# A change to a kernel

A Trainium2 kernel in raw Bass. Each change is traced through the code before it is run; then its result is given, and at the end why.

## The inputs

From the reference program:

~~~python
kernel_name = 'mk_perceiver_d1_seqx_r4_670a15'
~~~

The reference program's inputs, by name, type and shape:

~~~text
x: float32 [4, 256, 256]
ctx_1024: float32 [4, 4096, 256]
L0_xattn_w1_w: float32 [256, 256]
L0_xattn_w1_b: float32 [256]
L0_xattn_w2_w: float32 [256, 512]
L0_xattn_w2_b: float32 [256]
L0_attn_q_w: float32 [256, 256]
L0_attn_q_b: float32 [256]
L0_attn_k_w: float32 [256, 256]
L0_attn_k_b: float32 [256]
L0_attn_v_w: float32 [256, 256]
L0_attn_v_b: float32 [256]
L0_attn_o_w: float32 [256, 256]
L0_attn_o_b: float32 [256]
L0_ffn_gate_w: float32 [8, 256]
L0_ffn_wg: float32 [8, 1024, 256]
L0_ffn_wu: float32 [8, 1024, 256]
L0_ffn_wd: float32 [8, 256, 1024]
~~~

## The kernel

This version passes the check below. Parts that the changes do not touch are left out, as marked.

~~~python
import concourse.bass as bass
from concourse import mybir
from contextlib import ExitStack
F32 = mybir.dt.float32
I32 = mybir.dt.int32
ALU = mybir.AluOpType
ACT = mybir.ActivationFunctionType
X_AXIS = mybir.AxisListType.X
P = 128
BATCH, NTOK, D = 4, 256, 256
KEYS = 4096
TOK = BATCH * NTOK
TILES = TOK // P
TPB = NTOK // P
DC = D // P
KT = KEYS // P
BANK = 512
TPG = BANK // P
# ... lines 19 to 27 stand in the diff
NMAT = 3
MATGROUPS = MAT // BANK
SLOT_TILES = (TOK * TOPK + E * (P - 1)) // P
SLOTS = SLOT_TILES * P
EPS = 1e-5
LOWEST = -3.0e38
MASKED = -1.0e30
FIRST = 1
EPB = E // BATCH
def perceiver(nc, x, ctx, w1_w, w1_b, w2_w, w2_b, q_w, q_b, k_w, k_b, v_w, v_b, o_w, o_b,
              gate_w, wg, wu, wd, out):
    stack = ExitStack()
    with stack:
        def sb(name, cols, dt=F32):
            return stack.enter_context(nc.sbuf_tensor(name, [P, cols], dt))
        def sem(name):
            return stack.enter_context(nc.semaphore(name))
        wt_dram = nc.dram_tensor("turned_weights", [E, P, NMAT * MAT], F32).ap()
        xg_dram = nc.dram_tensor("rows_by_expert", [SLOTS, D], F32).ap()
        yg_dram = nc.dram_tensor("results_by_expert", [SLOTS, D], F32).ap()
        region_a = sb("region_a", 2 * KT * D)
        region_s = sb("region_s", TPB * KEYS)
        region_w = sb("region_w", 4 * MAT)
        def cut(region, widths):
            at, parts = 0, []
            for w in widths:
                parts.append(region[:, at:at + w])
                at += w
            assert at <= region.shape[1], (at, region.shape)
            return parts
        ctx_sb = [region_a[:, n * KT * D:(n + 1) * KT * D].rearrange("p (t d) -> p t d", t=KT) for n in range(2)]
        scores = [region_s[:, n * KEYS:(n + 1) * KEYS] for n in range(TPB)]
        w_nat0, w_nat1, w_turn0, w_turn1 = cut(region_w, [MAT] * 4)
        w_nat, w_turn = [w_nat0, w_nat1], [w_turn0, w_turn1]
        xn_f, xnT_f, w1_nat, w2_nat, q_nat, k_nat, v_nat, o_nat = cut(
# ... lines 63 to 83 stand in the diff
        x3n = x3n_f.rearrange("p (t d) -> p t d", t=TILES)
        x3nT = x3nT_f.rearrange("p (c n) -> p c n", c=DC)
        silu, hid = [silu0, silu1], [hid0, hid1]
        xg0, xg1, xgT0, xgT1, hidT0, hidT1, yt0, yt1 = cut(
            region_w, [D] * 2 + [DC * P] * 2 + [INNER] * 2 + [D] * 2)
        xg, xgT, hidT, yt = [xg0, xg1], [xgT0, xgT1], [hidT0, hidT1], [yt0, yt1]
        y_f = region_a[:, 0:2 * TILES * D]
# ... lines 91 to 93 left out
        bfT_t = sb("bfT", DC * TOK)
        bfT = bfT_t[:, :].rearrange("p (c n) -> p c n", c=DC)
        bf_st = [sb(f"bf_batch{n}", DC * NTOK)[:, :].rearrange("p (c n) -> p c n", c=DC) for n in range(2)]
        ctxT_t = sb("ctxT", 2 * DC * BANK)
        ctxT = ctxT_t[:, :].rearrange("p (r c n) -> p r c n", r=2, c=DC)
        pT_t = sb("probsT", 4 * BANK)
# ... lines 100 to 118 stand in the diff
        eps_c = sb("eps", 1)
        bn = sb("ln_stats", TILES * 6)[:, :].rearrange("p (t s) -> p t s", t=TILES)
# ... lines 121 to 125 left out
        lpart = sb("piece_sums", TPB * PIECES)[:, :].rearrange("p (t c) -> p t c", t=TPB)
        lsum = sb("sums", TPB)
# ... lines 128 to 136 stand in the diff
        lower_i = sb("lower_i", E * E)[:, :].rearrange("p (e f) -> p e f", e=E)
        place = sb("place", TILES * E)[:, :].rearrange("p (t e) -> p t e", t=TILES)
# ... lines 139 to 148 left out
        before = sb("counts_before", TILES * E)[:, :].rearrange("p (t e) -> p t e", t=TILES)
# ... lines 150 to 158 left out
        psum = stack.enter_context(nc.psum_tensor("psum", [P, 8 * BANK], F32))
        bank = [psum[:, n * BANK:(n + 1) * BANK] for n in range(8)]
        consts = sem("consts")
        pool_step = sem("pool_step")
        x_loaded, small_loaded = sem("x_loaded"), sem("small_loaded")
        zero_stored = sem("zero_stored")
        ctx_loaded = [[sem(f"ctx_loaded{n}_{q}") for q in range(4)] for n in range(2)]
        w_loaded = [sem(f"w_loaded{n}") for n in range(2)]
        w_stored = [sem(f"w_stored{n}") for n in range(2)]
        dve_step = sem("dve_step")
        var_ready, sd_ready, xn_ready = sem("var_ready"), sem("sd_ready"), sem("xn_ready")
        setup_done, setup_act, setup_dve = sem("setup_done"), sem("setup_act"), sem("setup_dve")
# ... lines 171 to 173 left out
        scores_done, scores_out = sem("scores_done"), sem("scores_out")
        max_ready, exp_done = sem("max_ready"), sem("exp_done")
        probs_turned, probsT_ready, pv_done = sem("probs_turned"), sem("probsT_ready"), sem("pv_done")
        w_turned, w_out = sem("w_turned"), sem("w_out")
# ... lines 178 to 190 stand in the diff
        slots_ready = sem("slots_ready")
        scattered = sem("scattered")
# ... lines 193 to 198 left out
        hid_turned, hidT_ready = sem("hid_turned"), sem("hidT_ready")
        y_done, y_ready = sem("y_done"), sem("y_ready")
# ... lines 201 to 208 stand in the diff
                 (k_nat.rearrange("p (c n) -> p c n", c=DC), k_w.rearrange("(c p) n -> p c n", p=P)),
                 (v_nat.rearrange("p (c n) -> p c n", c=DC), v_w.rearrange("(c p) n -> p c n", p=P)),
                 (o_nat.rearrange("p (c n) -> p c n", c=DC), o_w.rearrange("(c p) n -> p c n", p=P)),
                 (b1c[:, :], w1_b.rearrange("(c p) -> p c", p=P)),
                 (b2r[:, :], w2_b.rearrange("(a n) -> a n", a=1).broadcast_to([P, D])),
                 (vbr[:, :], v_b.rearrange("(a n) -> a n", a=1).broadcast_to([P, D])),
                 (obr[:, :], o_b.rearrange("(a n) -> a n", a=1).broadcast_to([P, D])),
# ... lines 216 to 231 stand in the diff
            def load_ctx(b, i, n):
                src = ctx[bass.ds(b, 1)].rearrange("a (p t) d -> p (a t) d", p=P)
                for q in range(4):
                    t = slice(q * KT // 4, (q + 1) * KT // 4)
                    sp.dma_start(ctx_sb[n][:, t, :], src[:, t, :]).then_inc(ctx_loaded[n][q], 16)
            def load_piece(b, k):
                e = b * EPB + k // NMAT
                m = k % NMAT
                if k >= 2:
                    sp.wait_ge(w_turned, b * (EPB * NMAT * MATGROUPS) + (k - 1) * MATGROUPS + FIRST)
                else:
                    sp.wait_ge(w_turned, b * (EPB * NMAT * MATGROUPS) + FIRST)
                if m < 2:
                    src = (wg, wu)[m][bass.ds(e, 1)].rearrange("a (c p) n -> p (a c) n", p=P)
                    dst = w_nat[k % 2].rearrange("p (c n) -> p c n", c=IC)
                else:
                    src = wd[bass.ds(e, 1)].rearrange("a (c p) n -> p (a c) n", p=P)
                    dst = w_nat[k % 2].rearrange("p (c n) -> p c n", c=DC)
# ... lines 250 to 279 left out
            def load_tile(j, n, waits):
# ... lines 281 to 284 left out
                rows = wt_dram[bass.ds(e, 1), :, :].rearrange("a p n -> p (a n)")
# ... lines 286 to 297 left out
            for t in range(TILES):
                sp.wait_ge(out_ready, t + 1)
                sp.dma_start(out.rearrange("b (t p) d -> p (b t) d", p=P)[:, t, :], x3n[:, t, :]).then_inc(out_stored, 16)
            sp.wait_ge(out_stored, 16 * TILES)
        @block.gpsimd
        def _(pool):
# ... lines 304 to 319 stand in the diff
                                    pattern=[[1, P]], channel_multiplier=-1).then_inc(consts, 1)
            nc.gpsimd.affine_select(out=lower_i, in_=lower_i, compare_op=ALU.is_gt, fill=0.0, base=0,
                                    pattern=[[1, E], [-1, E]], channel_multiplier=0).then_inc(consts, 1)
            nc.gpsimd.iota(steps[:, :], pattern=[[P, E]], base=0, channel_multiplier=0,
# ... lines 324 to 337 stand in the diff
            pool.wait_ge(setup_act, 11)
            with pool.Fori(0, BATCH // 2) as i:
                pool.wait_ge(scores_done, i * (2 * TPB * CHUNKS) + FIRST)
# ... lines 341 to 357 stand in the diff
                for n in range(TOPK):
                    pool.indirect_dma_start(
                        out=xg_dram, out_offset=bass.IndirectOffsetOnAxis(ap=slot[n][:, t:t + 1], axis=0),
                        in_=x3n[:, t, :], in_offset=None).then_inc(scattered, 16)
            pool.wait_ge(y_stored[0], 16 * ((SLOT_TILES + 1) // 2) + FIRST)
            pool.wait_ge(y_stored[1], 16 * (SLOT_TILES // 2) + FIRST)
            for t in range(TILES):
                for n in range(TOPK):
                    pool.indirect_dma_start(
                        out=y_of[:, n, t, :], out_offset=None,
                        in_=yg_dram, in_offset=bass.IndirectOffsetOnAxis(ap=slot[n][:, t:t + 1], axis=0)).then_inc(gathered[t], 16)
        @block.scalar
        def _(act):
# ... lines 371 to 373 left out
            def copy(dst, src):
                return nc.scalar.activation(dst, src, ACT.Copy)
# ... lines 376 to 379 left out
            for s in range(4):
                act.wait_ge(setup_done, s + 1)
                copy(xnT[:, s // 2, (s % 2) * BANK:(s % 2 + 1) * BANK], bank[s]).then_inc(setup_act, 1)
            act.wait_ge(setup_done, 5)
            copy(w1T, bank[4].rearrange("p (c n) -> p c n", c=DC)).then_inc(setup_act, 1)
            for s in range(2):
                act.wait_ge(setup_done, 6 + s)
                copy(w2T[:, 2 * s:2 * s + 2, :], bank[5 + s].rearrange("p (c n) -> p c n", c=2)).then_inc(setup_act, 1)
            act.wait_ge(b1_scaled, 1)
            for s in range(4):
                act.wait_ge(setup_done, 8 + s)
# ... lines 391 to 406 stand in the diff
                        act.wait_ge(ctx_turned, b * (CHUNKS * DC) + (ch * DC + c + 1))
                        if c == 0:
                            act.wait_ge(scores_done, b * (CHUNKS * TPB) + max(ch - 1, 0) * TPB + FIRST)
                        copy(ctxT[:, ch % 2, c, :], bank[c]).then_inc(ctxT_ready, 1)
                for t in range(TPB):
                    act.wait_ge(max_ready, b * TPB + t + 1)
                    if t == 0:
                        act.wait_ge(o_ready, b * TPB + FIRST)
                    for k in range(PIECES):
                        part = scores[t][:, k * (KEYS // PIECES):(k + 1) * (KEYS // PIECES)]
# ... lines 417 to 463 stand in the diff
                copy(x3nT[:, s // 2, (s % 2) * BANK:(s % 2 + 1) * BANK], bank[s]).then_inc(p3_act, 1)
            act.wait_ge(lm_ready, 1)
            nc.scalar.activation(ex, ex, ACT.Exp).then_inc(gate_exp, 1)
            def tile_silu(j, n):
                for half in range(2):
                    act.wait_ge(g_done, j * 2 + half + 1)
                    if half == 0 and j is not 0:
                        act.wait_ge(hid_ready, j)
                    nc.scalar.activation(silu[n][:, half * BANK:(half + 1) * BANK], bank[half], ACT.Silu).then_inc(silu_ready, 1)
            def tile_hidT(j, n):
                for half in range(2):
                    act.wait_ge(hid_turned, j * 2 + half + 1)
# ... lines 476 to 488 left out
        def _(dve):
            step = [0]
            def then(ins):
                step[0] += 1
                ins.then_inc(dve_step, 1)
                dve.wait_ge(dve_step, step[0])
# ... lines 495 to 518 left out
            with dve.Fori(0, BATCH) as b:
# ... lines 520 to 525 left out
                for ch in range(CHUNKS):
                    for t in range(TPB):
                        dve.wait_ge(scores_done, b * (CHUNKS * TPB) + (ch * TPB + t + 1) + FIRST)
                        nc.vector.tensor_scalar(scores[t][:, ch * BANK:(ch + 1) * BANK], bank[2 + t], 1.0, LOWEST, ALU.mult, ALU.max,
                                                accum_out=cmax[:, t, ch:ch + 1]).then_inc(scores_out, 1)
# ... lines 531 to 556 left out
                for t in range(TPB):
                    dve.wait_ge(o_turned, b * TPB + t + 1)
                    nc.vector.tensor_copy(oT[:, t], bank[7][:, t * D:(t + 1) * D].rearrange("p (c n) -> p c n", c=DC)).then_inc(oT_ready, 1)
                dve.wait_ge(fused_done, b + 1)
                part = xr[:, bass.ds(b * TPB, TPB), :]
                nc.vector.tensor_tensor(part, part, bank[6].rearrange("p (t d) -> p t d", t=TPB), ALU.add).then_inc(x1_ready, 1)
                assert mine[0] == PER
            step[0] += BATCH * PER
# ... lines 565 to 631 stand in the diff
            then(nc.vector.tensor_copy(lo, bank[4][:, 0:TILES * E].rearrange("p (t e) -> p t e", t=TILES)))
            for t in range(TILES):
                other = lo[:, t, :].rearrange("p (a f) -> p a f", a=1).broadcast_to([P, E, E])
                own = lo[:, t, :].rearrange("p (e a) -> p e a", a=1).broadcast_to([P, E, E])
                nc.vector.tensor_tensor(above[:, t], other, own, ALU.is_gt)
                last = nc.vector.tensor_tensor(ties[:, t], other, own, ALU.is_equal)
            then(last)
            flat = "p t e f -> p t (e f)"
# ... lines 640 to 723 left out
        def _(pe):
            def turn(dst, src):
                return nc.tensor.transpose(dst, src, ident[0:src.shape[0], 0:src.shape[0]])
            def turn_tiles(src, s):
                c, half = s // 2, s % 2
                for k in range(TPG):
                    last = turn(bank[s][:, k * P:(k + 1) * P], src[:, half * TPG + k, c * P:(c + 1) * P])
                return last
# ... lines 732 to 767 left out
            with pe.Fori(0, BATCH // 2) as i:
                for n in range(2):
# ... lines 770 to 843 left out
                    for t in range(TPB):
                        pe.wait_ge(oT_ready, b * TPB + t + 1 + FIRST)
# ... lines 846 to 849 left out
            pe.wait_ge(x1_ready, BATCH + FIRST)
            pe.wait_ge(w_out, BATCH * WGR + FIRST)
            for s in range(4):
                if s < 2:
# ... lines 854 to 936 stand in the diff
                if s < 2:
                    pe.wait_ge(xn_ready, 2 * TILES + TPG * (s + 1))
                turn_tiles(x3n, s).then_inc(p3_done, 1)
# ... lines 940 to 946 left out
            rows = chosen.rearrange("p t e -> p (t e)")
# ... lines 948 to 957 left out
            def tile_up(j, n, arrived):
                pe.wait_ge(up_loaded[n], arrived)
                pe.wait_ge(xgT_ready, j + 1)
                for m, done in enumerate((g_done, u_done)):
                    for half in range(2):
# ... lines 963 to 967 left out
                        for c in range(DC):
                            at = m * MAT + c * INNER + half * BANK
# ... lines 970 to 972 left out
            def tile_down(j, n, arrived):
# ... lines 974 to 977 left out
                for half in range(2):
                    for k in range(TPG):
                        at = (half * TPG + k) * P
# ... lines 981 to 1023 left out
~~~

## The check

Each version is built for the chip and then run in the instruction-level simulator with its race detector on. The run must end, and the outputs must be finite and agree with the reference within bounds. A version can fail by a data race, a semaphore race, a deadlock, NaN or inf, wrong values, a read of memory that it has not written, or a refusal by the build. The simulator fills memory that was never written with NaN and refuses most reads of bytes that still belong to an earlier tile. The race detector takes semaphore waits and drains, with what follows from them, as order. Queue order serves between TensorE's matmuls and transposes, except in the row-tile case below; on another engine it does not order a compute instruction's write after an earlier compute instruction's read, whatever the distance. It also counts as data races, when nothing orders them, two engines on one PSUM bank and 32-partition quadrant, reads included; two matmuls from different row tiles of one tiling mode into one bank and quadrant; and two Pool instructions in which different Q7 cores both read or both write the same 16 partitions, the cores being counted from each operand's start partition. A wait on an engine's compute instruction covers its earlier compute instructions. Most reads of SBUF or PSUM bytes last written under another tensor's name are refused, padding included.

## Change 1, to the kernel above

~~~diff
--- before.py
+++ after.py
@@ -19,9 +19,12 @@
 CHUNKS = KEYS // BANK
 PIECES = 4
 HEADS, DH, WIN = 16, 16, 64
-SPAN = P + WIN
-HC = 4
-PADTOK = WIN + NTOK
+HPC = P // DH
+SEEN = [P, P + WIN]
+KEY0 = [0, P - WIN]
+UNITS = [(t, hc) for t in range(2) for hc in range(DC)]
+GROUPS = [HPC * (t + 1) // 4 for t, _ in UNITS]
+GROUP0 = [sum(GROUPS[:u]) for u in range(len(UNITS))]
 E, INNER, TOPK = 8, 1024, 2
 IC = INNER // P
 MAT = D * INNER // P
@@ -63,21 +66,15 @@
             region_s, [TILES * D, DC * TOK, DC * D, DC * 2 * D, DC * D, DC * D, DC * D, DC * D])
         xn = xn_f.rearrange("p (t d) -> p t d", t=TILES)
         xnT = xnT_f.rearrange("p (c n) -> p c n", c=DC)
-        qT_f, kT_f, va_f, vb_f, x2nT_f = cut(
-            region_a, [HC * TOK, HC * BATCH * PADTOK, TILES * D, TILES * D, DC * BATCH * PADTOK])
-        qT = qT_f.rearrange("p (c n) -> p c n", c=HC)
-        kT = kT_f.rearrange("p (c b n) -> p c b n", c=HC, b=BATCH)
-        v_first = va_f.rearrange("p (t d) -> p t d", t=TILES)
-        v_last = vb_f.rearrange("p (t d) -> p t d", t=TILES)
-        x2nT = x2nT_f.rearrange("p (c b n) -> p c b n", c=DC, b=BATCH)
-        x2n_f, sl0, sl1, heads_f = cut(region_s, [TILES * D, HEADS // 2 * SPAN, HEADS // 2 * SPAN, TILES * D])
-        x2n = x2n_f.rearrange("p (t d) -> p t d", t=TILES)
-        local = [s.rearrange("p (j c k) -> p j c k", j=4, c=2) for s in (sl0, sl1)]
-        heads = heads_f.rearrange("p (t d) -> p t d", t=TILES)
-        headsT_f, q_st0, q_st1, k_st0, k_st1 = cut(region_w, [DC * TOK, HC * P, HC * P, HC * SPAN, HC * SPAN])
+        qT_f, kT_f, v_f, x2nT_f, sl0, sl1, sl2, sl3 = cut(region_a, [DC * TOK] * 4 + [HPC * P] * 2 + [HPC * NTOK] * 2)
+        qT, kT, x2nT = [r.rearrange("p (c n) -> p c n", c=DC) for r in (qT_f, kT_f, x2nT_f)]
+        v_tok = v_f.rearrange("p (t d) -> p t d", t=TILES)
+        local = [s.rearrange("p (h k) -> p h k", h=HPC) for s in (sl0, sl1, sl2, sl3)]
+        x2n = cut(region_s, [TILES * D])[0].rearrange("p (t d) -> p t d", t=TILES)
+        headsT_f, q_own0, q_own1, v_own_f = cut(region_w, [DC * TOK, HPC * P, HPC * P, TPB * DC * HPC * P])
         headsT = headsT_f.rearrange("p (c n) -> p c n", c=DC)
-        q_st = [s.rearrange("p (c n) -> p c n", c=HC) for s in (q_st0, q_st1)]
-        k_st = [s.rearrange("p (c n) -> p c n", c=HC) for s in (k_st0, k_st1)]
+        q_own = [s.rearrange("p (h n) -> p h n", h=HPC) for s in (q_own0, q_own1)]
+        v_own = v_own_f.rearrange("p (t c h n) -> p t c h n", t=TPB, c=DC, h=HPC)
         w_up = [region_a[:, n * 2 * MAT:(n + 1) * 2 * MAT] for n in range(2)]
         w_down = [region_a[:, (4 + n) * MAT:(5 + n) * MAT] for n in range(2)]
         x3n_f, x3nT_f, silu0, silu1, hid0, hid1 = cut(region_s, [TILES * D, DC * TOK] + [INNER] * 4)
@@ -100,19 +97,20 @@
         pT = pT_t[:, :].rearrange("p (r k n) -> p r k n", r=4, k=TPG)
         w1T = sb("w1T", DC * D)[:, :].rearrange("p (c n) -> p c n", c=DC)
         w2T = sb("w2T", 2 * DC * D)[:, :].rearrange("p (c n) -> p c n", c=2 * DC)
-        qwT = sb("qwT", DC * HC * P)[:, :].rearrange("p (c n) -> p c n", c=DC)
-        kwT = sb("kwT", DC * HC * P)[:, :].rearrange("p (c n) -> p c n", c=DC)
+        qwT = sb("qwT", DC * D)[:, :].rearrange("p (c n) -> p c n", c=DC)
+        kwT = sb("kwT", DC * D)[:, :].rearrange("p (c n) -> p c n", c=DC)
         vwT = sb("vwT", DC * D)[:, :].rearrange("p (c n) -> p c n", c=DC)
         owT = sb("owT", DC * D)[:, :].rearrange("p (c n) -> p c n", c=DC)
         gwT = sb("gwT", DC * E)[:, :].rearrange("p (c e) -> p c e", c=DC)
         ident = sb("ident", P)
         zeros = sb("zeros", D)
-        mask = sb("mask", TPB * SPAN)[:, :].rearrange("p (t k) -> p t k", t=TPB)
+        mask = [sb(f"mask{t}", SEEN[t]) for t in range(TPB)]
+        head_rows = sb("head_rows", HPC)
         earlier = sb("earlier", P)
         ones = sb("ones", P)
         b1c = sb("b1_cols", DC)
-        qbc = sb("qb_cols", HC)
-        kbc = sb("kb_cols", HC)
+        qbc = sb("qb_cols", DC)
+        kbc = sb("kb_cols", DC)
         b2r = sb("b2_rows", D)
         vbr = sb("vb_rows", D)
         obr = sb("ob_rows", D)
@@ -128,9 +126,9 @@
         linv = sb("inv_sums", TPB)
         o_sb = sb("cross_out", TPB * D)[:, :].rearrange("p (t d) -> p t d", t=TPB)
         oT = sb("cross_outT", TPB * D)[:, :].rearrange("p (t c n) -> p t c n", t=TPB, c=DC)
-        hmax = sb("head_max", 2 * 8)[:, :].rearrange("p (s j c) -> p s j c", s=2, j=4)
-        hsum = sb("head_sum", 2 * HEADS)[:, :].rearrange("p (t h) -> p t h", t=TPB)
-        hinv = sb("head_inv", 2 * HEADS)[:, :].rearrange("p (t h) -> p t h", t=TPB)
+        hmax, hbias, hsum, hinv = [sb(name, len(UNITS) * HPC)[:, :].rearrange("p (u h) -> p u h", u=len(UNITS))
+                                   for name in ("head_max", "head_bias", "head_sum", "head_inv")]
+        pause = sb("pause", 1)
         lo = sb("logits", TILES * E)[:, :].rearrange("p (t e) -> p t e", t=TILES)
         above = sb("above", TILES * E * E)[:, :].rearrange("p (t e f) -> p t e f", t=TILES, e=E)
         ties = sb("ties", TILES * E * E)[:, :].rearrange("p (t e f) -> p t e f", t=TILES, e=E)
@@ -178,13 +176,13 @@
         o_ready, o_turned, oT_ready = sem("o_ready"), sem("o_turned"), sem("oT_ready")
         fused_done, x1_ready = sem("fused_done"), sem("x1_ready")
         p2_done, p2_act, p2_dve = sem("p2_done"), sem("p2_act"), sem("p2_dve")
-        staged = sem("staged")
-        local_done, local_out = sem("local_done"), sem("local_out")
-        centred, local_exp = sem("centred"), sem("local_exp")
-        first_turned, last_turned = sem("first_turned"), sem("last_turned")
-        first_ready, last_ready = sem("first_ready"), sem("last_ready")
-        localpv_done, heads_ready = sem("localpv_done"), sem("heads_ready")
-        p2c_done, p2c_act, x2_ready = sem("p2c_done"), sem("p2c_act"), sem("x2_ready")
+        zeroed = sem("zeroed")
+        q_ready, v_ready = sem("q_ready"), sem("v_ready")
+        local_done, row_max, bias_ready, local_exp = sem("local_done"), sem("row_max"), sem("bias_ready"), sem("local_exp")
+        inv_ready, normed = sem("inv_ready"), sem("normed")
+        local_turned, localT_ready, localpv_done = sem("local_turned"), sem("localT_ready"), sem("localpv_done")
+        heads_ready = sem("heads_ready")
+        p2c_done = sem("p2c_done")
         p3_done, p3_act, logits_out = sem("p3_done"), sem("p3_act"), sem("logits_out")
         lm_ready, gate_exp = sem("lm_ready"), sem("gate_exp_done")
         chosen_ready, ranks_done = sem("chosen_ready"), sem("ranks_done")
@@ -201,8 +199,8 @@
         y_stored = [sem(f"y_stored{n}") for n in range(2)]
         gathered = [sem(f"gathered{n}") for n in range(TILES)]
         out_ready, out_stored = sem("out_ready"), sem("out_stored")
-        rooms = [w_turned, pv_done, scores_done, local_done, o_ready, localpv_done, probs_turned, *w_stored, last_turned,
-                 probsT_ready, scores_out, w_out, x1_ready, oT_ready, local_out, first_ready, last_ready, heads_ready, *y_stored]
+        rooms = [w_turned, pv_done, scores_done, local_done, o_ready, localpv_done, probs_turned, *w_stored, local_turned,
+                 probsT_ready, scores_out, w_out, x1_ready, oT_ready, row_max, localT_ready, heads_ready, *y_stored]
         small = [(w1_nat.rearrange("p (c n) -> p c n", c=DC), w1_w.rearrange("(c p) n -> p c n", p=P)),
                  (w2_nat.rearrange("p (c n) -> p c n", c=DC), w2_w.rearrange("(c p) n -> p c n", p=P)),
                  (q_nat.rearrange("p (c n) -> p c n", c=DC), q_w.rearrange("(c p) n -> p c n", p=P)),
@@ -216,16 +214,13 @@
                  ]
         for c in range(DC):
             small.append((gwT[:, c, :], gate_w[:, c * P:(c + 1) * P].rearrange("e p -> p e")))
-        for j in range(4):
-            small += [(cols[32 * j:32 * j + DH, :], b.rearrange("(c j i) -> j i c", j=4, i=DH)[j])
-                      for cols, b in ((qbc, q_b), (kbc, k_b))]
+        small += [(cols[:, :], b.rearrange("(c p) -> p c", p=P)) for cols, b in ((qbc, q_b), (kbc, k_b))]
         N_SMALL = len(small)
-        N_CONST = 14
+        N_CONST = 11
         block = stack.enter_context(nc.Block())
         @block.sync
         def _(sp):
             sp.dma_start(xr, x.rearrange("b (t p) d -> p (b t) d", p=P)).then_inc(x_loaded, 16)
-            sp.wait_ge(consts, N_CONST)
             for dst, src in small:
                 with nc.allow_non_contiguous_dma(reason="a few small columns, once"):
                     sp.dma_start(dst, src).then_inc(small_loaded, 16)
@@ -304,16 +299,14 @@
             for room in rooms:
                 pool.sem_inc(room, FIRST)
             nc.gpsimd.memset(zeros[:, :], 0.0).then_inc(consts, 1)
-            nc.gpsimd.memset(qbc[:, :], 0.0).then_inc(consts, 1)
-            nc.gpsimd.memset(kbc[:, :], 0.0).then_inc(consts, 1)
-            nc.gpsimd.memset(qwT, 0.0).then_inc(consts, 1)
-            nc.gpsimd.memset(kwT, 0.0).then_inc(consts, 1)
             nc.gpsimd.memset(eps_c[:, :], EPS).then_inc(consts, 1)
             nc.gpsimd.memset(ones[:, :], 1.0).then_inc(consts, 1)
             nc.gpsimd.memset(ident[:, :], 0.0).then_inc(pool_step, 1)
-            nc.gpsimd.memset(mask, 0.0).then_inc(pool_step, 1)
+            nc.gpsimd.memset(mask[0][:, :], 0.0).then_inc(pool_step, 1)
+            nc.gpsimd.memset(mask[1][:, :], 0.0).then_inc(pool_step, 1)
+            nc.gpsimd.memset(head_rows[:, :], 1.0).then_inc(pool_step, 1)
             nc.gpsimd.memset(lower_i, 1.0).then_inc(pool_step, 1)
-            pool.wait_ge(pool_step, 3)
+            pool.wait_ge(pool_step, 5)
             nc.gpsimd.affine_select(out=ident[:, :], in_=ident[:, :], compare_op=ALU.not_equal, fill=1.0, base=0,
                                     pattern=[[-1, P]], channel_multiplier=1).then_inc(consts, 1)
             nc.gpsimd.affine_select(out=earlier[:, :], in_=ones[:, :], compare_op=ALU.is_gt, fill=0.0, base=0,
@@ -324,14 +317,17 @@
                            allow_small_or_imprecise_dtypes=True).then_inc(consts, 1)
             nc.gpsimd.iota(tileno[:, :], pattern=[[1, SLOT_TILES]], base=0, channel_multiplier=0,
                            allow_small_or_imprecise_dtypes=True).then_inc(consts, 1)
-            nc.gpsimd.affine_select(out=mask, in_=mask, compare_op=ALU.is_ge, fill=MASKED, base=0,
-                                    pattern=[[0, TPB], [1, SPAN]], channel_multiplier=-1).then_inc(pool_step, 1)
-            pool.wait_ge(pool_step, 4)
-            nc.gpsimd.affine_select(out=mask, in_=mask, compare_op=ALU.is_ge, fill=MASKED, base=WIN,
-                                    pattern=[[0, TPB], [-1, SPAN]], channel_multiplier=1).then_inc(pool_step, 1)
-            pool.wait_ge(pool_step, 5)
-            nc.gpsimd.affine_select(out=mask[:, 0, :], in_=mask[:, 0, :], compare_op=ALU.is_ge, fill=MASKED, base=-WIN,
-                                    pattern=[[1, SPAN]], channel_multiplier=0).then_inc(consts, 2)
+            for t in range(TPB):
+                nc.gpsimd.affine_select(out=mask[t][:, :], in_=mask[t][:, :], compare_op=ALU.is_ge, fill=MASKED, base=t * P - KEY0[t],
+                                        pattern=[[-1, SEEN[t]]], channel_multiplier=1).then_inc(pool_step, 1)
+            nc.gpsimd.affine_select(out=head_rows[:, :], in_=head_rows[:, :], compare_op=ALU.is_ge, fill=0.0, base=0,
+                                    pattern=[[-DH, HPC]], channel_multiplier=1).then_inc(pool_step, 1)
+            pool.wait_ge(pool_step, 8)
+            for t in range(TPB):
+                nc.gpsimd.affine_select(out=mask[t][:, :], in_=mask[t][:, :], compare_op=ALU.is_ge, fill=MASKED, base=WIN - t * P + KEY0[t],
+                                        pattern=[[1, SEEN[t]]], channel_multiplier=-1).then_inc(consts, 1)
+            nc.gpsimd.affine_select(out=head_rows[:, :], in_=head_rows[:, :], compare_op=ALU.is_ge, fill=0.0, base=DH - 1,
+                                    pattern=[[DH, HPC]], channel_multiplier=-1).then_inc(consts, 1)
             pool.wait_ge(consts, N_CONST)
             pool.dma_start(xg_dram.rearrange("(t p) d -> p t d", p=P),
                            zeros[:, :].rearrange("p (a d) -> p a d", a=1).broadcast_to([P, SLOT_TILES, D])).then_inc(zero_stored, 16)
@@ -341,17 +337,19 @@
                 for n in range(2):
                     nc.gpsimd.tensor_copy(bf_st[n], bfT[:, :, bass.ds(i * (2 * NTOK) + n * NTOK, NTOK)]).then_inc(bf_ready, 1)
             pool.wait_ge(pv_done, BATCH * TPB * CHUNKS + FIRST)
-            nc.gpsimd.memset(x2nT[:, :, :, 0:WIN], 0.0).then_inc(staged, 1)
-            nc.gpsimd.memset(kT[:, :, :, 0:WIN], 0.0).then_inc(staged, 1)
-            pool.wait_ge(p2_act, 4 + 4 * HC)
-            pool.wait_ge(w_stored[0], 16 * E * NMAT // 2 + FIRST)
-            pool.wait_ge(w_stored[1], 16 * E * NMAT // 2 + FIRST)
-            pool.wait_ge(staged, 2)
+            pool.wait_ge(w_turned, BATCH * EPB * NMAT * MATGROUPS + FIRST)
+            for n in range(2):
+                pool.wait_ge(w_stored[n], 16 * E * NMAT // 2 + FIRST)
+            nc.gpsimd.memset(v_own_f, 0.0).then_inc(zeroed, 1)
+            for hc in range(DC):
+                nc.gpsimd.memset(local[DC + hc][:, :, 0:KEY0[1]], 0.0).then_inc(zeroed, 1)
+            pool.wait_ge(p2_act, 4 + 2 * DC)
             with pool.Fori(0, BATCH) as b:
-                pool.wait_ge(local_done, b * (2 * TPB) + FIRST)
-                for t in range(TPB):
-                    nc.gpsimd.tensor_copy(q_st[t], qT[:, :, bass.ds(b * NTOK + t * P, P)]).then_inc(staged, 1)
-                    nc.gpsimd.tensor_copy(k_st[t], kT[:, :, bass.ds(b, 1), t * P:t * P + SPAN].rearrange("p c a n -> p c (a n)")).then_inc(staged, 1)
+                for u, (t, hc) in enumerate(UNITS):
+                    pool.wait_ge(local_done, b * len(UNITS) + max(u - 1, 0) + FIRST)
+                    src = qT[:, hc, bass.ds(b * NTOK + t * P, P)].rearrange("p (a n) -> p a n", a=1).broadcast_to([P, HPC, P])
+                    own = head_rows[:, :].rearrange("p (h a) -> p h a", a=1).broadcast_to([P, HPC, P])
+                    nc.gpsimd.tensor_tensor(q_own[u % 2], src, own, ALU.mult).then_inc(q_ready, 1)
             pool.wait_ge(slots_ready, 1)
             pool.wait_ge(zero_stored, 16)
             for t in range(TILES):
@@ -391,16 +389,9 @@
                 kc, half = s // 2, s % 2
                 nc.scalar.activation(bfT[:, kc, half * BANK:(half + 1) * BANK], bank[(7 + s) % 8], ACT.Identity,
                                      bias=b1c[:, kc:kc + 1], scale=float(D) ** -0.5).then_inc(setup_act, 1)
-            for s, (dst, padded) in enumerate(((qwT, True), (kwT, True), (vwT, False), (owT, False))):
+            for s, dst in enumerate((qwT, kwT, vwT, owT)):
                 act.wait_ge(setup_done, 16 + s)
-                src = bank[(15 + s) % 8]
-                if padded:
-                    for c in range(DC):
-                        last = copy(dst[:, c, :].rearrange("p (h s) -> p h s", s=32)[:, :, 0:DH],
-                                    src[:, c * D:(c + 1) * D].rearrange("p (h i) -> p h i", i=DH))
-                else:
-                    last = copy(dst, src.rearrange("p (c n) -> p c n", c=DC))
-                last.then_inc(setup_act, 1)
+                copy(dst, bank[(15 + s) % 8].rearrange("p (c n) -> p c n", c=DC)).then_inc(setup_act, 1)
             with act.Fori(0, BATCH) as b:
                 for ch in range(CHUNKS):
                     for c in range(DC):
@@ -417,47 +408,45 @@
                         nc.scalar.activation(part, part, ACT.Exp, bias=nmax[:, t:t + 1],
                                              accum_out=lpart[:, t, k:k + 1]).then_inc(exp_done, 1)
             sqrt_of_var(2)
-            act.wait_ge(staged, 2)
             for s in range(4):
                 act.wait_ge(p2_done, s + 1)
-                c, half = s // 2, s % 2
-                copy(x2nT[:, c, 2 * half:2 * half + 2, WIN:PADTOK],
-                     bank[s].rearrange("p (b n) -> p b n", b=2)).then_inc(p2_act, 1)
-            for s in range(4, 4 + 2 * HC):
+                copy(x2nT[:, s // 2, (s % 2) * BANK:(s % 2 + 1) * BANK], bank[s]).then_inc(p2_act, 1)
+            for s in range(4, 4 + 4 * DC):
                 act.wait_ge(p2_done, s + 1)
-                c, half = (s - 4) // 2, s % 2
-                nc.scalar.activation(qT[:, c, half * BANK:(half + 1) * BANK], bank[s % 8], ACT.Identity,
-                                     bias=qbc[:, c:c + 1]).then_inc(p2_act, 1)
-            for s in range(4 + 2 * HC, 4 + 4 * HC):
-                act.wait_ge(p2_done, s + 1)
-                c, half = (s - 4 - 2 * HC) // 2, s % 2
-                nc.scalar.activation(kT[:, c, 2 * half:2 * half + 2, WIN:PADTOK],
-                                     bank[s % 8].rearrange("p (b n) -> p b n", b=2), ACT.Identity,
-                                     bias=kbc[:, c:c + 1]).then_inc(p2_act, 1)
-            with act.Fori(0, BATCH) as b:
-                def local_softmax(n):
-                    act.wait_ge(centred, b * 4 + n + 1)
-                    flat = (sl0, sl1)[n % 2]
-                    nc.scalar.activation(flat, flat, ACT.Exp, scale=float(DH) ** -0.5).then_inc(local_exp, 1)
-                def local_turn(n):
-                    for g in range(2):
-                        act.wait_ge(first_turned, b * 8 + n * 2 + g + 1)
-                        if g == 0:
-                            act.wait_ge(localpv_done, b * 4 + n + FIRST)
-                        copy(pT[:, g], bank[4 + g].rearrange("p (k n) -> p k n", k=4)).then_inc(first_ready, 1)
-                        act.wait_ge(last_turned, b * 8 + n * 2 + g + 1 + FIRST)
-                        copy(pT[0:WIN, 2 + g], bank[6][0:WIN].rearrange("p (k n) -> p k n", k=4)).then_inc(last_ready, 1)
-                local_softmax(0)
-                local_softmax(1)
-                local_turn(0)
-                local_softmax(2)
-                local_turn(1)
-                local_softmax(3)
-                local_turn(2)
-                local_turn(3)
-            for s in range(4):
-                act.wait_ge(p2c_done, s + 1)
-                copy(headsT[:, s // 2, (s % 2) * BANK:(s % 2 + 1) * BANK], bank[s]).then_inc(p2c_act, 1)
+                dst, bias = ((qT, qbc), (kT, kbc))[(s - 4) // (2 * DC)]
+                c, half = (s - 4) // 2 % DC, s % 2
+                nc.scalar.activation(dst[:, c, half * BANK:(half + 1) * BANK], bank[s % 8], ACT.Identity,
+                                     bias=bias[:, c:c + 1]).then_inc(p2_act, 1)
+            def local_softmax(b, u):
+                t = UNITS[u][0]
+                act.wait_ge(bias_ready, b * len(UNITS) + u + 1)
+                for h in range(HPC):
+                    part = local[u][:, h, KEY0[t]:KEY0[t] + SEEN[t]]
+                    last = nc.scalar.activation(part, part, ACT.Exp, bias=hbias[:, u, h:h + 1], scale=float(DH) ** -0.5,
+                                                accum_out=hsum[:, u, h:h + 1])
+                last.then_inc(local_exp, 1)
+            def local_evict(b, u):
+                for g in range(GROUP0[u], GROUP0[u] + GROUPS[u]):
+                    act.wait_ge(local_turned, b * sum(GROUPS) + g + 1 + FIRST)
+                    if g == GROUP0[u]:
+                        act.wait_ge(localpv_done, b * len(UNITS) + u + FIRST)
+                    copy(pT[:, g % 4], bank[4 + g % 2].rearrange("p (k n) -> p k n", k=TPG)).then_inc(localT_ready, 1)
+            def local_batch(b, more):
+                local_evict(b, 0)
+                local_softmax(b, 2)
+                local_evict(b, 1)
+                local_softmax(b, 3)
+                local_evict(b, 2)
+                if more:
+                    local_softmax(b + 1, 0)
+                local_evict(b, 3)
+                if more:
+                    local_softmax(b + 1, 1)
+            local_softmax(0, 0)
+            local_softmax(0, 1)
+            with act.Fori(0, BATCH - 1) as b:
+                local_batch(b, True)
+            local_batch(BATCH - 1, False)
             sqrt_of_var(3)
             for s in range(4):
                 act.wait_ge(p3_done, s + 1)
@@ -565,67 +554,75 @@
             dve.wait_ge(x1_ready, BATCH + FIRST)
             dve.wait_ge(probs_turned, BATCH * TPB * CHUNKS + FIRST)
             layer_norm(x2n, 2)
-            for b in range(BATCH):
-                for part, rows in enumerate((P, WIN)):
-                    s = 4 + 4 * HC + 2 * b + part
-                    dve.wait_ge(p2_done, s + 1)
-                    nc.vector.tensor_tensor((v_first, v_last)[part][0:rows, 2 * b:2 * b + 2, :],
-                                            bank[s % 8][0:rows].rearrange("p (t d) -> p t d", t=2),
-                                            vbr[0:rows, :].rearrange("p (a d) -> p a d", a=1).broadcast_to([rows, 2, D]),
-                                            ALU.add).then_inc(p2_dve, 1)
-            step_at2 = step[0]
-            PER2 = 2 * 4 + 4
-            with dve.Fori(0, BATCH) as b:
-                mine2 = [0]
-                def then_l(ins):
-                    mine2[0] += 1
-                    ins.then_inc(dve_step, 1)
-                    dve.wait_ge(dve_step, b * PER2 + (step_at2 + mine2[0]))
-                def centre(n):
-                    t = n // 2
-                    dve.wait_ge(local_done, b * 4 + n + 1 + FIRST)
-                    dve.wait_ge(last_turned, b * 8 + max(n - 1, 0) * 2 + FIRST)
-                    s = local[n % 2]
-                    psl = psum[:, 0:4 * BANK].rearrange("p (j c k) -> p j c k", j=4, c=2)[:, :, :, 0:SPAN]
-                    for c in range(2):
-                        last = nc.vector.tensor_tensor(s[:, :, c, :], psl[:, :, c, :],
-                                                       mask[:, t:t + 1, :].broadcast_to([P, 4, SPAN]), ALU.add)
-                    last.then_inc(local_out, 1)
-                    dve.wait_ge(local_out, b * 4 + n + 1 + FIRST)
-                    m = hmax[:, n % 2]
-                    then_l(nc.vector.tensor_reduce(m, s, axis=X_AXIS, op=ALU.max))
-                    f = (sl0, sl1)[n % 2].rearrange("p (h k) -> p h k", k=SPAN)
-                    mf = m.rearrange("p j c -> p (j c)").rearrange("p (h a) -> p h a", a=1)
-                    nc.vector.tensor_tensor(f, f, mf.broadcast_to([P, 8, SPAN]), ALU.subtract).then_inc(centred, 1)
-                def sums(n):
-                    t, h = n // 2, n % 2
-                    dve.wait_ge(local_exp, b * 4 + n + 1)
-                    dst = hsum[:, t, 8 * h:8 * h + 8].rearrange("p (c j) -> p j c", c=2)
-                    then_l(nc.vector.tensor_reduce(dst, local[n % 2], axis=X_AXIS, op=ALU.add))
-                def out_heads(t):
-                    then_l(nc.vector.reciprocal(hinv[:, t, :], hsum[:, t, :]))
-                    dve.wait_ge(localpv_done, b * 4 + 2 * t + 2 + FIRST)
-                    inv = hinv[:, t, :].rearrange("p (h a) -> p h a", a=1).broadcast_to([P, HEADS, DH])
-                    nc.vector.tensor_tensor(heads[:, bass.ds(b * TPB + t, 1), :].rearrange("p a (h i) -> p (a h) i", h=HEADS),
-                                            bank[7][:, 0:D].rearrange("p (h i) -> p h i", h=HEADS), inv, ALU.mult).then_inc(heads_ready, 1)
-                centre(0)
-                centre(1)
-                sums(0)
-                centre(2)
-                sums(1)
-                out_heads(0)
-                centre(3)
-                sums(2)
-                sums(3)
-                then_l(nc.vector.memset(hmax[:, 0], 0.0))
-                then_l(nc.vector.memset(hmax[:, 1], 0.0))
-                out_heads(1)
-                assert mine2[0] == PER2, mine2
-            step[0] += BATCH * PER2
-            for s in range(4):
-                dve.wait_ge(p2c_done, 4 + s + 1)
+            for s in range(4):
+                dve.wait_ge(p2_done, 4 + 4 * DC + s + 1)
+                nc.vector.tensor_tensor(v_tok[:, 2 * s:2 * s + 2, :], bank[(4 + 4 * DC + s) % 8].rearrange("p (t d) -> p t d", t=2),
+                                        vbr[:, :].rearrange("p (a d) -> p a d", a=1).broadcast_to([P, 2, D]),
+                                        ALU.add).then_inc(p2_dve, 1)
+            dve.wait_ge(p2_dve, 4)
+            dve.wait_ge(zeroed, 1 + DC)
+            def local_values(b):
+                dve.wait_ge(localpv_done, b * len(UNITS) + FIRST)
+                for t in range(TPB):
+                    for hc in range(DC):
+                        dst = v_own_f[:, (t * DC + hc) * HPC * P:(t * DC + hc + 1) * HPC * P]
+                        dst = dst.rearrange("p (h n) -> p h n", h=HPC)
+                        for h in range(HPC):
+                            cols = slice(h * DH, (h + 1) * DH)
+                            last = nc.vector.tensor_copy(dst[:, h, cols], v_tok[:, bass.ds(b * TPB + t, 1), hc * P + h * DH:hc * P + (h + 1) * DH].rearrange("p a n -> p (a n)"))
+                last.then_inc(v_ready, 1)
+            def local_max(b, u):
+                t = UNITS[u][0]
+                dve.wait_ge(local_done, b * len(UNITS) + u + 1 + FIRST)
+                wide = P if t == 0 else NTOK
+                nc.vector.memset(pause[:, 0:1], 0.0)
+                for h in range(HPC):
+                    at = (u * HPC * P if t == 0 else 0) + h * wide
+                    last = nc.vector.tensor_tensor_reduce(
+                        out=local[u][:, h, KEY0[t]:KEY0[t] + SEEN[t]], in0=psum[:, at:at + SEEN[t]], in1=mask[t][:, :],
+                        scale=1.0, scalar=LOWEST, op0=ALU.add, op1=ALU.max, accum_out=hmax[:, u, h:h + 1])
+                last.then_inc(row_max, 1)
+                dve.wait_ge(row_max, b * len(UNITS) + u + 1 + FIRST)
+                nc.vector.tensor_scalar(hbias[:, u, :], hmax[:, u, :], -float(DH) ** -0.5, None, ALU.mult).then_inc(bias_ready, 1)
+            def local_norm(b, u):
+                t = UNITS[u][0]
+                dve.wait_ge(local_exp, b * len(UNITS) + u + 1)
+                nc.vector.reciprocal(hinv[:, u, :], hsum[:, u, :]).then_inc(inv_ready, 1)
+                dve.wait_ge(inv_ready, b * len(UNITS) + u + 1)
+                part = local[u][:, :, KEY0[t]:KEY0[t] + SEEN[t]]
+                nc.vector.tensor_tensor(part, part, hinv[:, u, :].rearrange("p (h a) -> p h a", a=1).broadcast_to([P, HPC, SEEN[t]]),
+                                        ALU.mult).then_inc(normed, 1)
+            def local_out(b, u):
+                t, hc = UNITS[u]
+                dve.wait_ge(localpv_done, b * len(UNITS) + u + 1 + FIRST)
+                nc.vector.tensor_copy(headsT[:, hc, bass.ds(b * NTOK + t * P, P)], bank[6 + u % 2][:, 0:P]).then_inc(heads_ready, 1)
+            def local_batch(b, more):
+                local_norm(b, 0)
+                local_max(b, 2)
+                local_norm(b, 1)
+                local_out(b, 0)
+                local_max(b, 3)
+                local_norm(b, 2)
+                local_out(b, 1)
+                if more:
+                    local_max(b + 1, 0)
+                local_norm(b, 3)
+                local_out(b, 2)
+                if more:
+                    local_max(b + 1, 1)
+                local_out(b, 3)
+                if more:
+                    local_values(b + 1)
+            local_values(0)
+            local_max(0, 0)
+            local_max(0, 1)
+            with dve.Fori(0, BATCH - 1) as b:
+                local_batch(b, True)
+            local_batch(BATCH - 1, False)
+            for s in range(4):
+                dve.wait_ge(p2c_done, s + 1)
                 part = xr[:, 2 * s:2 * s + 2, :]
-                then(nc.vector.tensor_tensor(part, part, bank[4 + s].rearrange("p (t d) -> p t d", t=2), ALU.add))
+                then(nc.vector.tensor_tensor(part, part, bank[s].rearrange("p (t d) -> p t d", t=2), ALU.add))
                 then(nc.vector.tensor_tensor(part, part, obr[:, :].rearrange("p (a d) -> p a d", a=1).broadcast_to([P, 2, D]), ALU.add))
             layer_norm(x3n, 3)
             dve.wait_ge(p3_done, 5)
@@ -854,83 +851,81 @@
                     pe.wait_ge(xn_ready, TILES + TPG * (s + 1))
                 turn_tiles(x2n, s).then_inc(p2_done, 1)
             pe.wait_ge(p2_act, 4)
-            pe.wait_ge(staged, 2)
-            for s in range(4, 4 + 4 * HC):
-                w = qwT if s < 4 + 2 * HC else kwT
-                c4, half = (s - 4) // 2 % HC, s % 2
+            for s in range(4, 4 + 4 * DC):
+                w = (qwT, kwT)[(s - 4) // (2 * DC)]
+                hc, half = (s - 4) // 2 % DC, s % 2
                 if s >= 8:
                     pe.wait_ge(p2_act, s - 7)
                 for c in range(DC):
-                    last = nc.tensor.matmul(bank[s % 8].rearrange("p (b n) -> p b n", b=2), w[:, c, c4 * P:(c4 + 1) * P],
-                                            x2nT[:, c, 2 * half:2 * half + 2, WIN:PADTOK], start=c == 0, stop=c == DC - 1)
+                    last = nc.tensor.matmul(bank[s % 8], w[:, c, hc * P:(hc + 1) * P], x2nT[:, c, half * BANK:(half + 1) * BANK],
+                                            start=c == 0, stop=c == DC - 1)
                 last.then_inc(p2_done, 1)
-            for b in range(BATCH):
-                for part, rows in enumerate((P, WIN)):
-                    s = 4 + 4 * HC + 2 * b + part
-                    if s < 8 + 4 + 4 * HC:
-                        pe.wait_ge(p2_act, s - 7)
-                    else:
-                        pe.wait_ge(p2_dve, s - 7 - 4 - 4 * HC)
-                    for t in range(TPB):
-                        at = t * P + part * P
-                        for c in range(DC):
-                            last = nc.tensor.matmul(bank[s % 8][0:rows, t * D:(t + 1) * D], x2nT[:, c, b, at:at + rows], vwT[:, c, :],
-                                                    start=c == 0, stop=c == DC - 1)
-                    last.then_inc(p2_done, 1)
-            pe.wait_ge(p2_act, 4 + 4 * HC)
-            pe.wait_ge(p2_dve, 2 * BATCH)
-            with pe.Fori(0, BATCH) as b:
-                def local_score(n):
-                    t, h = n // 2, n % 2
-                    pe.wait_ge(staged, b * (2 * TPB) + 2 + 2 * (t + 1))
-                    pe.wait_ge(local_out, b * 4 + n + FIRST)
-                    for c in range(2):
-                        for j in range(4):
-                            rows = slice(32 * j, 32 * j + DH)
-                            last = nc.tensor.matmul(bank[j][:, c * D:c * D + SPAN], q_st[t][rows, 2 * h + c, :], k_st[t][rows, 2 * h + c, :],
-                                                    start=True, stop=True)
-                    last.then_inc(local_done, 1)
-                def local_weigh(n):
-                    t, h = n // 2, n % 2
-                    pe.wait_ge(local_exp, b * 4 + n + 1)
-                    for g in range(2):
-                        pe.wait_ge(first_ready, b * 8 + n * 2 + FIRST)
-                        pe.wait_ge(last_ready, b * 8 + n * 2 + g + FIRST)
-                        for j in range(4):
-                            last = turn(bank[4 + g][:, j * P:(j + 1) * P], local[n % 2][:, j, g, 0:P])
-                        last.then_inc(first_turned, 1)
-                        for j in range(4):
-                            last = turn(bank[6][0:WIN, j * P:(j + 1) * P], local[n % 2][:, j, g, P:SPAN])
-                        last.then_inc(last_turned, 1)
-                    if h == 0:
-                        pe.wait_ge(heads_ready, b * TPB + t + FIRST)
-                    for g in range(2):
-                        pe.wait_ge(first_ready, b * 8 + n * 2 + g + 1 + FIRST)
-                        pe.wait_ge(last_ready, b * 8 + n * 2 + g + 1 + FIRST)
-                        for j in range(4):
-                            cols = slice(((2 * h + g) * 4 + j) * DH, ((2 * h + g) * 4 + j + 1) * DH)
-                            tile = bass.ds(b * TPB + t, 1)
-                            nc.tensor.matmul(bank[7][:, cols], pT[:, g, j, :], v_first[:, tile, cols].rearrange("p a n -> p (a n)"),
-                                             start=True, stop=False)
-                            last = nc.tensor.matmul(bank[7][:, cols], pT[0:WIN, 2 + g, j, :], v_last[0:WIN, tile, cols].rearrange("p a n -> p (a n)"),
-                                                    start=False, stop=True)
-                    last.then_inc(localpv_done, 1)
-                local_score(0)
-                local_score(1)
-                local_weigh(0)
-                local_score(2)
-                local_weigh(1)
-                local_score(3)
-                local_weigh(2)
-                local_weigh(3)
-            pe.wait_ge(heads_ready, TILES + FIRST)
-            for s in range(4):
-                turn_tiles(heads, s).then_inc(p2c_done, 1)
-            pe.wait_ge(p2c_act, 4)
-            for s in range(4):
+            for s in range(4):
+                at = 4 + 4 * DC + s
+                pe.wait_ge(p2_act, at - 7)
                 for t in range(2):
                     for c in range(DC):
-                        last = nc.tensor.matmul(bank[4 + s][:, t * D:(t + 1) * D], headsT[:, c, (2 * s + t) * P:(2 * s + t + 1) * P],
+                        last = nc.tensor.matmul(bank[at % 8][:, t * D:(t + 1) * D], x2nT[:, c, (2 * s + t) * P:(2 * s + t + 1) * P],
+                                                vwT[:, c, :], start=c == 0, stop=c == DC - 1)
+                last.then_inc(p2_done, 1)
+            pe.wait_ge(p2_act, 4 + 4 * DC)
+            pe.wait_ge(p2_dve, 4)
+            pe.wait_ge(zeroed, 1 + DC)
+            def local_score(b, u):
+                t, hc = UNITS[u]
+                pe.wait_ge(q_ready, b * len(UNITS) + u + 1)
+                pe.wait_ge(row_max, b * len(UNITS) + u + FIRST)
+                for h in range(HPC):
+                    at = u * HPC * P + h * P if t == 0 else h * NTOK
+                    last = nc.tensor.matmul(psum[:, at:at + SEEN[t]], q_own[u % 2][:, h, :],
+                                            kT[:, hc, bass.ds(b * NTOK + KEY0[t], SEEN[t])], start=True, stop=True)
+                last.then_inc(local_done, 1)
+            def local_weigh(b, u):
+                t, hc = UNITS[u]
+                pe.wait_ge(normed, b * len(UNITS) + u + 1)
+                tiles = t + 1
+                heads = TPG // tiles
+                def local_turn(g):
+                    at = GROUP0[u] + g
+                    pe.wait_ge(localT_ready, b * sum(GROUPS) + max(at - 1, 0) + FIRST)
+                    for k in range(TPG):
+                        h, kt = g * heads + k // tiles, k % tiles
+                        last = turn(bank[4 + at % 2][:, k * P:(k + 1) * P], local[u][:, h, kt * P:(kt + 1) * P])
+                    last.then_inc(local_turned, 1)
+                local_turn(0)
+                if u == 0:
+                    pe.wait_ge(v_ready, b + 1)
+                pe.wait_ge(heads_ready, b * len(UNITS) + max(u - 1, 0) + FIRST)
+                for g in range(GROUPS[u]):
+                    if g + 1 < GROUPS[u]:
+                        local_turn(g + 1)
+                    pe.wait_ge(localT_ready, b * sum(GROUPS) + GROUP0[u] + g + 1 + FIRST)
+                    for k in range(TPG):
+                        h, kt = g * heads + k // tiles, k % tiles
+                        last = nc.tensor.matmul(bank[6 + u % 2][:, 0:P], v_own[:, kt, hc, h, :], pT[:, (GROUP0[u] + g) % 4, k, :],
+                                                start=g == 0 and k == 0, stop=g == GROUPS[u] - 1 and k == TPG - 1)
+                last.then_inc(localpv_done, 1)
+            def local_batch(b, more):
+                local_weigh(b, 0)
+                local_score(b, 2)
+                local_weigh(b, 1)
+                local_score(b, 3)
+                local_weigh(b, 2)
+                if more:
+                    local_score(b + 1, 0)
+                local_weigh(b, 3)
+                if more:
+                    local_score(b + 1, 1)
+            local_score(0, 0)
+            local_score(0, 1)
+            with pe.Fori(0, BATCH - 1) as b:
+                local_batch(b, True)
+            local_batch(BATCH - 1, False)
+            pe.wait_ge(heads_ready, BATCH * len(UNITS) + FIRST)
+            for s in range(4):
+                for t in range(2):
+                    for c in range(DC):
+                        last = nc.tensor.matmul(bank[s][:, t * D:(t + 1) * D], headsT[:, c, (2 * s + t) * P:(2 * s + t + 1) * P],
                                                 owT[:, c, :], start=c == 0, stop=c == DC - 1)
                 last.then_inc(p2c_done, 1)
             for s in range(4):
~~~

### Trace

1. The diff, in order.
 - Constants: HPC=8, SEEN=[128,192], KEY0=[0,64], UNITS=(0,0),(0,1),(1,0),(1,1), GROUPS=[2,2,4,4], GROUP0=[0,2,4,8].
 - Views of region_a, region_s and region_w are recut.
 - qwT and kwT shrink to DC*D; mask becomes two tensors; head_rows, hbias and pause are new, and hmax/hsum/hinv change shape.
 - Semaphores and `rooms` are replaced.
 - Small loads: qbc and kbc take one DMA each; N_CONST is 11; sync's consts wait goes.
 - Pool: new memsets and masks, zeroing of v_own and local, and the q_own products.
 - ACT: plain weight copies, evictions, exp per head.
 - DVE: values, max, norm, out. PE: score, weigh, and projection into banks 0..3.

2. Do the cuts fit? region_a is 2*32*256=16384 columns. Its cut is 4*2048+2*1024+2*2048=14336. region_w is 4*2048=8192, and its cut is 2048+1024+1024+2*2*8*128=8192, exact. The SBUF total falls, since two weight tensors lose 512 columns each.

3. Constant counts. `pool.wait_ge(pool_step, 5)`: ident, two masks, head_rows and lower_i make 5. Two mask selects and one head_rows select make 8. consts: zeros, eps, ones (3), ident, earlier, lower_i (6), steps, tileno (8), two masks, head_rows (11). N_CONST matches. Each in-place select follows a wait covering the previous writer.

4. Mask values. First select: t*P-KEY0+p-k>=0 means key<=query. Second: WIN-t*P+KEY0+k-p>=0 means key>=query-64. That is the old window. head_rows is one where 16h<=p<=16h+15. Right.

5. Sync's lost `sp.wait_ge(consts, N_CONST)`: who relied on it? The loads' own destinations qbc and kbc are no longer memset. Whether PE, ACT or DVE wait on consts themselves stands in left-out lines; no guess is made. For the new masks, DVE waits `zeroed`, which Pool raises after its own `pool.wait_ge(consts, N_CONST)`, so those reads are ordered.

6. Zeroing. v_own covers old w_nat and w_turn bytes. Pool waits w_turned at 4*2*3*4+1=97, and w_stored at 16*12+1 on both. These cover PE reads and DMA reads. local[2] and local[3] columns 0:64 lie in region_a, after pv_done. ACT no longer waits `staged` before x2nT, but p2_done is on PE after every pv matmul, and a wait on an engine's compute instruction covers its earlier compute instructions. Closed.

7. Projection. ACT s=4..7 goes to qT and 8..11 to kT; PE picks weights by the same (s-4)//4. p2_act ends at 12. V uses at=12..15, banks 4..7, with waits 5..8, exactly the evictions of s=4..7. Pool waits p2_act 8, when qT is whole. kT is guarded by PE's wait for 12.

8. q_own slots. Unit U=4b+u reuses the slot of U-2, needing U-1 scores done. Pool waits 4b+max(u-1,0)+1, the seed being 1: u=0 demands 4b, u=1 4b, u=2 4b+1, u=3 4b+2. All are sufficient, and each demanded score precedes the one fed.

9. Score banks. u=0: columns 0..1023; u=1: 1024..2047; u=2,3: h*256, 192 wide, up to 1984. No matmul crosses a 512 column bank. `pe.wait_ge(row_max, b * len(UNITS) + u + FIRST)` demands all earlier units' maxima, so DVE reading banks 0..3 never meets PE writing them. PE's other work then is in banks 4..7.

10. local_max: one PSUM and one SBUF input, fp32, so the rule of at most one PSUM tensor input is kept. scalar LOWEST seeds max. hmax is read only after `dve.wait_ge(row_max, ...)`, which closes the same-engine read-after-write. pause: is its repeated memset a race? The same row_max wait covers the earlier one, and nobody reads it. The bias is -0.25*max, the exp scale 0.25. The diagonal is never masked, so sums exceed zero.

11. Reuse across batches. local[0] rewritten by local_max(b+1,0): DVE has passed local_out(b,0), which waited localpv_done 4b+1 plus the seed, after PE's turns. local[1]: out1 precedes max'1's place. local[2], local[3]: out2 and out3 end batch b. hbias and hmax: norm waited local_exp. hinv: read by norm, then normed, PE, localpv_done, out. hsum: ACT waits the next bias_ready, later in DVE order than the reciprocal.

12. Weigh, turns. Group `at` uses bank 4+at%2 and waits at-1 evictions, so at-2 is out. Twelve groups per batch keep parity. pT slots 0..3: a unit has at most four groups, and ACT's first copy waits all earlier units' localpv_done. Could turn(g+1) come too late? For u=2, at=5 waits 4 of this batch's evictions, which units 0 and 1 supply; at=6 waits 5, which group 4 supplies.

13. PV. lhsT is v_own [keys,128 channels], nonzero only in head h; rhs is pT [keys, queries]. Bank 6+u%2 accumulates heads from the first start to the last stop, with turns in other banks. The columns of keys 0..63 at t=1 are zeros by the Pool memset, so no NaN. heads_ready 4b+max(u-1,0)+1 frees the bank of u-2; u=0 demands all earlier ones.

14. v_own: `dve.wait_ge(localpv_done, b * len(UNITS) + FIRST)` holds the overwrite until the batch before is read; zeroed and p2_dve 4 order the first.

15. Is there a cycle? PE: score0, score1, weigh0, score2, weigh1, score3, weigh2, score'0, weigh3, score'1. DVE: max0, max1, norm0, max2, norm1, out0, max3, norm2, out1, max'0, norm3, out2, max'1, out3, values'. ACT: exp0, exp1, evict0, exp2, evict1, exp3, evict2, exp'0, evict3, exp'1. score2 needs max1; max2 needs weigh0, which needs norm0 and evict0, both earlier. weigh2 needs norm2 after max3 after score3, before it. evict3 follows exp'0, which needs max'0 and score'0, both ahead of weigh3. norm3 needs exp3. No cycle. The last batch simply drops the primed entries; local_values(b+1) precedes weigh'0's v_ready wait.

16. Tail. heads_ready 17 covers all headsT writes. Banks 0..3 are free after row_max. DVE's additions finish before layer_norm(x3n), whose xn_ready PE awaits before turning into banks 0..3. dve_step gets no increment in the new loop, matching the removed `step[0] += BATCH * PER2`. How the expert weight loads guard region_a is left out.

17. Weighing: no printed line breaks order, bounds or values. The riskiest access is DVE's rewrite of local buffers against PE's turns, closed by local_out's localpv_done wait. What remains are the unseen consts waits and unseen users of changed semaphores. Forecast: a pass.

Verdict before the run: it passes the check (chance of passing: 80 in 100).

### Result

The version passed the check.

## Why change 1 passed

A near version deadlocked:

~~~text
DeadlockException: Deadlock detected!
simulate(): machine quiescent with 30 timeline(s) still parked — deadlock:
  core 0 I-1540: parked on SemWait { wait: SyncWait { sync_type: semaphore, id: 154, ant_name: Some("local_turned"), wait_mode: sem_ge_reg, wait_value: None, wait_reg: Some("DVE_tmp_1537") }, receive_overhead_ns: 7 }
  core 0 I-191: parked on SemWait { wait: SyncWait { sync_type: semaphore, id: 166, ant_name: Some("slots_ready"), wait_mode: sem_ge_imm, wait_value: Some(1), wait_reg: None }, receive_overhead_ns: 0 }
[cut]
~~~

From that version to this one:

~~~diff
--- before.py
+++ after.py
@@ -575,5 +575,4 @@
                 t = UNITS[u][0]
                 dve.wait_ge(local_done, b * len(UNITS) + u + 1 + FIRST)
-                dve.wait_ge(local_turned, b * sum(GROUPS) + FIRST)
                 wide = P if t == 0 else NTOK
                 nc.vector.memset(pause[:, 0:1], 0.0)
~~~

The tightest place is DVE's rewrite of `local[0]` by `local_max(b + 1, 0)`, called inside batch b while PE may still turn that batch's tiles. `local_out(b, 0)` stands earlier in DVE's order and waits `localpv_done` for unit 0. That wait covers PE's earlier turns of `local[0]`, so no further wait is needed. `local_out(b, 1)` does the same for `local[1]`.

The near version added `dve.wait_ge(local_turned, b * sum(GROUPS) + FIRST)` to `local_max`. Called with b + 1 = 1, it asks for 12 + 1 = 13, that is, all twelve groups of batch 0. Units 0 to 2 bring only 2 + 2 + 4 = 8, with the seed 9. The last four are unit 3's turns, and PE's `pe.wait_ge(normed, b * len(UNITS) + u + 1)` holds them until `local_norm(b, 3)`, which DVE issues after this `local_max`. DVE waits for PE and PE for DVE.

The message agrees: I-1540 is parked on `local_turned` with a register named `DVE_tmp_1537`, likely this wait. I-191, on `slots_ready`, is likely a later stage starved by it.

The rule comes from the code: an engine may not wait for work that needs its own later instruction. The message shows the deadlock.

On a chip. No chip run of this version is shown, and a pass in the simulator leaves that open.

The trace in hindsight. The decisive steps are 11, which puts the earlier `local_out` waits before the rewrites, and 15, whose engine orders show no cycle.

Step 6 is false in "v_own covers old w_nat and w_turn bytes". headsT and q_own take 2048 + 1024 + 1024 = 4096 columns, so v_own covers only w_turn0 and w_turn1, while w_nat lies under headsT and q_own. Pool's waits and DVE's wait on `zeroed` still order those writes.

Step 5 left the const waits of other engines to left-out lines, and step 16 left the expert weight loads there. The pass settles both for the checker.

To carry over. When a pipelined loop issues the next batch's work before this batch is finished, work out which units a batch-wide wait really demands, and check that none of them depends on an instruction the waiting engine issues later; an earlier wait on the same engine may already protect the buffer.
